# Value projection moved one turn later, with double-buffered front activations, re-dealt shared PSUM banks and finer input loads

A Trainium2 kernel in raw Bass, reviewed for correctness before it was run.

## The reference

~~~python
import numpy as np
import jax
import jax.numpy as jnp
def _softmax(x, axis=-1):
    return jax.nn.softmax(x, axis=axis)
def _gelu(x):
    return jax.nn.gelu(x, approximate=True)
def _silu(x):
    return jax.nn.silu(x)
def _sigmoid(x):
    return jax.nn.sigmoid(x)
def _layernorm(x, axis=-1, eps=1e-05):
    m = jnp.mean(x, axis=axis, keepdims=True)
    v = jnp.var(x, axis=axis, keepdims=True)
    return (x - m) / jnp.sqrt(v + eps)
def _scatter_add(tgt, idx, src, axis=0):
    return tgt.at[idx].add(src)
def _segment_sum(src, seg, n):
    return jax.ops.segment_sum(src, seg, n)
kernel_name = 'mk_xattn_ffn_d1_seqx_r8_0bf208'
def setup_inputs(seed: int=0):
    np.random.seed(seed)
    _w = jnp.asarray
    def _rec_inputs():
        import jax
        import jax.numpy as jnp
        _rk = jax.random.key(seed)
        x = -0.0002928 + 1 * jax.random.normal(jax.random.fold_in(_rk, 1), (64, 64, 128), jnp.float32)
        _lenS = 64 - jax.random.randint(jax.random.fold_in(_rk, 7), (64,), 0, max(1, 64 // 4) + 1, jnp.int32)
        _lenS2 = 64 - jax.random.randint(jax.random.fold_in(_rk, 8), (64,), 0, max(1, 64 // 4) + 1, jnp.int32)
        _ctx_1024P = jax.random.normal(jax.random.fold_in(_rk, 11), (64, 16, 128), jnp.float32)
        _ctx_1024c = jax.random.dirichlet(jax.random.fold_in(_rk, 511), 0.3 * jnp.ones((16,), jnp.float32), (64, 64))
        _ctx_1024t = jnp.einsum('bsk,bkd->bsd', _ctx_1024c, _ctx_1024P)
        _ctx_1024t = _ctx_1024t * jax.lax.rsqrt(jnp.mean(jnp.square(_ctx_1024t)) + 1e-12) * 0.953939
        ctx_1024 = -1.39393e-06 + 0.999914 * (_ctx_1024t + 0.3 * jax.random.normal(jax.random.fold_in(_rk, 611), (64, 64, 128), jnp.float32))
        return (x, ctx_1024)
    x, ctx_1024 = _rec_inputs()
    def _L0_xattn_setup():
        import jax, jax.numpy as jnp
        import numpy as np
        D_MODEL = 128
        N_HEADS = 16
        D_K = D_MODEL // N_HEADS
        key = jax.random.key(seed)
        ks = jax.random.split(key, 12)
        B, S, D = (2, 256, D_MODEL)
        scale = 1.0 / np.sqrt(D)
        inp = {'q': jax.random.normal(ks[0], (B, S, D), jnp.float32), 'k': jax.random.normal(ks[1], (B, S, D), jnp.float32), 'v': jax.random.normal(ks[2], (B, S, D), jnp.float32), 'w_q': jax.random.normal(ks[3], (D, D), jnp.float32) * scale, 'b_q': jax.random.normal(ks[4], (D,), jnp.float32) * scale, 'w_k': jax.random.normal(ks[5], (D, D), jnp.float32) * scale, 'b_k': jax.random.normal(ks[6], (D,), jnp.float32) * scale, 'w_v': jax.random.normal(ks[7], (D, D), jnp.float32) * scale, 'b_v': jax.random.normal(ks[8], (D,), jnp.float32) * scale, 'w_o': jax.random.normal(ks[9], (D, D), jnp.float32) * scale, 'b_o': jax.random.normal(ks[10], (D,), jnp.float32) * scale}
        return inp
    _L0_xattn_all = _L0_xattn_setup()
    _L0_xattn_in = {k: v for k, v in _L0_xattn_all.items() if k in ('w_q', 'b_q', 'w_k', 'b_k', 'w_v', 'b_v', 'w_o', 'b_o')}
    del _L0_xattn_all
    def _L0_ffn_setup():
        import jax, jax.numpy as jnp
        import numpy as np
        import math
        D_IN = 128
        FEATURES = (512, 512, 128)
        BATCH, SEQ = (8, 256)
        def _conn_dense(kernel_bool, x):
            w = jnp.where(kernel_bool, jnp.float32(1.0), jnp.float32(-1.0))
            return x @ w
        key = jax.random.key(seed)
        kx, kk0, kk1, kk2 = jax.random.split(key, 4)
        x = jax.random.normal(kx, (BATCH, SEQ, D_IN), dtype=jnp.float32)
        k0 = jax.random.randint(kk0, (2 * D_IN, FEATURES[0]), 0, 2).astype(jnp.bool_)
        k1 = jax.random.randint(kk1, (FEATURES[0], FEATURES[1]), 0, 2).astype(jnp.bool_)
        k2 = jax.random.randint(kk2, (FEATURES[1], FEATURES[2]), 0, 2).astype(jnp.bool_)
        s0 = jnp.asarray(1.0 / math.sqrt(2 * D_IN), dtype=jnp.float32)
        s1 = jnp.asarray(1.0 / math.sqrt(FEATURES[0]), dtype=jnp.float32)
        s2 = jnp.asarray(1.0 / math.sqrt(FEATURES[1]), dtype=jnp.float32)
        return {'x': x, 'k0': k0, 'k1': k1, 'k2': k2, 's0': s0, 's1': s1, 's2': s2}
    _L0_ffn_all = _L0_ffn_setup()
    _L0_ffn_in = {k: v for k, v in _L0_ffn_all.items() if k in ('k0', 'k1', 'k2', 's0', 's1', 's2')}
    del _L0_ffn_all
    return {'x': x, 'ctx_1024': ctx_1024, 'L0_xattn_w_q': _L0_xattn_in['w_q'], 'L0_xattn_b_q': _L0_xattn_in['b_q'], 'L0_xattn_w_k': _L0_xattn_in['w_k'], 'L0_xattn_b_k': _L0_xattn_in['b_k'], 'L0_xattn_w_v': _L0_xattn_in['w_v'], 'L0_xattn_b_v': _L0_xattn_in['b_v'], 'L0_xattn_w_o': _L0_xattn_in['w_o'], 'L0_xattn_b_o': _L0_xattn_in['b_o'], 'L0_ffn_k0': _L0_ffn_in['k0'], 'L0_ffn_k1': _L0_ffn_in['k1'], 'L0_ffn_k2': _L0_ffn_in['k2'], 'L0_ffn_s0': _L0_ffn_in['s0'], 'L0_ffn_s1': _L0_ffn_in['s1'], 'L0_ffn_s2': _L0_ffn_in['s2']}
def reference(x, ctx_1024, L0_xattn_w_q, L0_xattn_b_q, L0_xattn_w_k, L0_xattn_b_k, L0_xattn_w_v, L0_xattn_b_v, L0_xattn_w_o, L0_xattn_b_o, L0_ffn_k0, L0_ffn_k1, L0_ffn_k2, L0_ffn_s0, L0_ffn_s1, L0_ffn_s2):
    import jax
    import jax.numpy as jnp
    def _L0_xattn_ref(q, k, v, w_q, b_q, w_k, b_k, w_v, b_v, w_o, b_o):
        import jax, jax.numpy as jnp
        import numpy as np
        D_MODEL = 128
        N_HEADS = 16
        D_K = D_MODEL // N_HEADS
        B, S, D = q.shape
        H, Dk = (N_HEADS, D_K)
        def proj(x, w, b):
            y = jnp.einsum('bsd,ed->bse', x, w) + b
            return y.reshape(B, S, H, Dk).transpose(0, 2, 1, 3)
        query = proj(q, w_q, b_q)
        key = proj(k, w_k, b_k)
        value = proj(v, w_v, b_v)
        scores = jnp.einsum('bhqd,bhkd->bhqk', query, key) / jnp.sqrt(jnp.asarray(Dk, query.dtype))
        attn = jax.nn.softmax(scores, axis=-1)
        x = jnp.einsum('bhqk,bhkd->bhqd', attn, value)
        x = x.transpose(0, 2, 1, 3).reshape(B, S, D)
        return jnp.einsum('bsd,ed->bse', x, w_o) + b_o
    def _L0_ffn_ref(x, k0, k1, k2, s0, s1, s2):
        import jax, jax.numpy as jnp
        import numpy as np
        import math
        D_IN = 128
        FEATURES = (512, 512, 128)
        BATCH, SEQ = (8, 256)
        def _conn_dense(kernel_bool, x):
            w = jnp.where(kernel_bool, jnp.float32(1.0), jnp.float32(-1.0))
            return x @ w
        h = jnp.concatenate([x, -x], axis=-1)
        h = s0 * _conn_dense(k0, h)
        h = jax.nn.relu(h) * 2
        h = s1 * _conn_dense(k1, h)
        h = jax.nn.relu(h) * 2
        h = s2 * _conn_dense(k2, h)
        return h
    x = x + _L0_xattn_ref(_layernorm(x, axis=-1), ctx_1024, ctx_1024, L0_xattn_w_q, L0_xattn_b_q, L0_xattn_w_k, L0_xattn_b_k, L0_xattn_w_v, L0_xattn_b_v, L0_xattn_w_o, L0_xattn_b_o)
    x = x + _L0_ffn_ref(_layernorm(x, axis=-1), L0_ffn_k0, L0_ffn_k1, L0_ffn_k2, L0_ffn_s0, L0_ffn_s1, L0_ffn_s2)
    return x
_drawn_inputs = setup_inputs
def setup_inputs(seed=0):
    import zlib
    import numpy as np
    out = dict(_drawn_inputs(seed))
    spreads = {}
    factors = {'L0_xattn_b_q': 2.852, 'L0_xattn_b_k': 8.0}
    for name, (base, spread) in spreads.items():
        noise = np.random.default_rng([zlib.crc32(name.encode()), seed]).standard_normal(out[name].shape)
        drawn = base * np.exp(spread * noise) if base else spread * noise
        out[name] = jnp.asarray(drawn.astype(out[name].dtype))
    for name, factor in factors.items():
        out[name] = (out[name] * factor).astype(out[name].dtype)
    return out
~~~

## The kernel before

This version passed the check below.

~~~python
from contextlib import ExitStack
import concourse.bass as bass
from concourse import mybir
F32 = mybir.dt.float32
F32R = mybir.dt.float32r
U8 = mybir.dt.uint8
U32 = mybir.dt.uint32
ALU = mybir.AluOpType
ACT = mybir.ActivationFunctionType
AX = mybir.AxisListType
P = 128
SEQ = 64
HEADS = 16
DH = P // HEADS
HP = HEADS // 2
G = 4
NB = 4
CH = NB * SEQ
TILES = CH // P
UNITS = 2 * TILES
UH = HEADS // 2
SLOTS = UNITS
FF = 512
FM = FF // P
FT = 2 * FM // 2
VC = DH + 1
OC = 2 * 2 * VC
EPS = 1e-5
SCALE = float(DH) ** -0.5
LAG = 4
MISC = [
    ("front_t", 0, 0), ("out_t1", 3, 1), ("wo", 3, 1), ("qk", 0, 0), ("pv0", 2, 1), ("out_t0", 2, 0),
    ("xn2_t", 3, 1), ("y_t", 4, 0), ("pv1", 2, 1), ("v", 0, 0), ("y", 4, 1),
]
LOADS = [(0, 1, None), (1, 3, None), (3, 8, 1), (8, 16, 2)]
def program(nc, x, ctx_in, w_q, b_q, w_k, b_k, w_v, b_v, w_o, b_o, k0, k1, k2, s0, s1, s2, out):
    chunks = x.shape[0] * x.shape[1] // CH
    turns = chunks + LAG
    x_v = x.rearrange("b s d -> (b s) d").rearrange("(t p) d -> p t d", p=P)
    ctx_v = ctx_in.rearrange("b s d -> (b s) d").rearrange("(t p) d -> p t d", p=P)
    out_v = out.rearrange("b s d -> (b s) d").rearrange("(t p) d -> p t d", p=P)
    q_scr = nc.dram_tensor("q_scr", [2, G, 2, 2, DH * G, CH], F32, kind="Internal").ap()
    k_scr = nc.dram_tensor("k_scr", [2, G, 2, DH * G, CH], F32, kind="Internal").ap()
    def live(c):
        return 0 <= c < chunks
    def misc_lag_bank(name):
        return next((lag, b) for n, lag, b in MISC if n == name)
    def misc_used(name, c):
        lag, bank_no = misc_lag_bank(name)
        turn, place = c + lag, [n for n, _, _ in MISC].index(name)
        return sum(live(t - l) for t in range(turn + 1) for m, (_, l, b) in enumerate(MISC)
                   if b == bank_no and (t < turn or m < place))
    def wait(eng, sem, value):
        if value > 0:
            eng.wait_ge(sem, value)
    with ExitStack() as stack:
        def sb(name, shape, dt=F32):
            return stack.enter_context(nc.sbuf_tensor(name, shape, dt))
        def bank(name):
            return stack.enter_context(nc.psum_tensor(name, [P, 512], F32))
        def sem(name):
            return stack.enter_context(nc.semaphore(name))
        x_all = sb("x_all", [P, chunks * TILES, P])
        ctx_all = sb("ctx_all", [P, chunks * TILES, P])
        xn = sb("xn", [P, TILES, P])
        front = sb("front", [P, 2, CH])
        parts = sb("parts", [P, 2, 2, CH], F32R)
        q_st = [sb(f"q_st{n}", [P, G, NB, 2 * SEQ], F32R) for n in range(2)]
        k_st = [sb(f"k_st{n}", [P, G, 4, CH], F32R) for n in range(2)]
        v_bd = [sb(f"v_bd{n}", [P, NB, HP, 2 * VC]) for n in range(2)]
        row_max = [sb(f"row_max{n}", [P, UH]) for n in range(2)]
        shifted = [sb(f"shifted{n}", [P, UH * SEQ]) for n in range(2)]
        probs = [sb(f"probs{n}", [P, UH // 2, P]) for n in range(UNITS)]
        inv_den = [sb(f"inv_den{n}", [P, HP, 2]) for n in range(TILES)]
        attn = [sb(f"attn{n}", [P, HP, 2, DH]) for n in range(TILES)]
        attn_t = sb("attn_t", [P, CH])
        xn2 = sb("xn2", [P, TILES, P])
        xn2_t = sb("xn2_t", [P, 2, CH], F32R)
        h1 = sb("h1", [P, 2, FM, CH], F32R)
        h2 = sb("h2", [P, 2, FM, CH], F32R)
        y_t = sb("y_t", [P, CH])
        st1, st2 = (sb(f"st{n}", [P, TILES, 6]) for n in (1, 2))
        mv1, mv2 = (sb(f"mv{n}", [P, TILES, 2]) for n in (1, 2))
        ve1, ve2 = (sb(f"ve{n}", [P, TILES]) for n in (1, 2))
        rs1, rs2 = (sb(f"rs{n}", [P, TILES]) for n in (1, 2))
        w_nat = sb("w_nat", [P, 4, P])
        wq_t, wk_t, wv_t, wo_t = (sb(f"{n}_t", [P, P]) for n in ("wq", "wk", "wv", "wo"))
        bq_c, bk_c, bv_c = (sb(f"b{n}_c", [P, 1]) for n in "qkv")
        bo_row = sb("bo_row", [P, P])
        bv_rep = sb("bv_rep", [P, P])
        k0_sb = sb("k0_sb", [P, 2, FF], U8)
        k1_sb = sb("k1_sb", [P, FM, FF], U8)
        k2_sb = sb("k2_sb", [P, FM, P], U8)
        k0_diff = sb("k0_diff", [P, FF])
        w0 = sb("w0", [P, FF], F32R)
        w1 = sb("w1", [P, FM, FF], F32R)
        w2 = sb("w2", [P, FM, P], F32R)
        s_raw = sb("s_raw", [P, 3])
        s_pos, s_neg, s_sgn, s_sgn2, s_nsgn, s_abs = (
            sb(f"s_{n}", [P, 3]) for n in ("pos", "neg", "sgn", "sgn2", "nsgn", "abs"))
        s_01, s_01x4, s_fin = (sb(f"s_{n}", [P, 1]) for n in ("01", "01x4", "fin"))
        ident = sb("ident", [P, P])
        ones = sb("ones", [P, P])
        minus_half = sb("minus_half", [P, TILES])
        score_ps = [bank(f"score_ps{n}") for n in range(2)]
        turned_ps = [bank(f"turned_ps{n}") for n in range(2)]
        ffn_ps = [bank(f"ffn_ps{n}") for n in range(2)]
        misc_ps = [bank(f"misc_ps{n}") for n in range(2)]
        in_w = sem("in_w")
        in_b = sem("in_b")
        in_k = sem("in_k")
        in_s = sem("in_s")
        ones_made = sem("ones_made")
        ident_made = sem("ident_made")
        half_made = sem("half_made")
        k_zeroed = sem("k_zeroed")
        q_zeroed = sem("q_zeroed")
        v_zeroed = sem("v_zeroed")
        v_ones = sem("v_ones")
        scale_step = sem("scale_step")
        w_turned = sem("w_turned")
        w_kept = sem("w_kept")
        bv_made = sem("bv_made")
        bo_made = sem("bo_made")
        bo_kept = sem("bo_kept")
        ffn_w_made = sem("ffn_w_made")
        x_in = [sem(f"x_in{n}") for n in range(len(LOADS))]
        ctx_loaded = [sem(f"ctx_loaded{n}") for n in range(len(LOADS))]
        out_done = sem("out_done")
        q_written, k_written = sem("q_written"), sem("k_written")
        stacks_in = [sem(f"stacks_in{n}") for n in range(2)]
        st1_done, mv1_done, ve1_done, rs1_done, xn_done = (
            sem(n) for n in ("st1_done", "mv1_done", "ve1_done", "rs1_done", "xn_done"))
        x_biased = sem("x_biased")
        front_turned, qk_made, qk_hi, v_made = (
            sem(n) for n in ("front_turned", "qk_made", "qk_hi", "v_made"))
        scores_made, max_made, shift_done, scores_turned, exp_done = (
            sem(n) for n in ("scores_made", "max_made", "shift_done", "scores_turned", "exp_done"))
        pv_made, den_done, attn_turned, wo_made = (
            sem(n) for n in ("pv_made", "den_done", "attn_turned", "wo_made"))
        st2_done, mv2_done, ve2_done, rs2_done, xn2_done = (
            sem(n) for n in ("st2_done", "mv2_done", "ve2_done", "rs2_done", "xn2_done"))
        xn2_turned, xn2_hi = sem("xn2_turned"), sem("xn2_hi")
        ffn_made, ffn_hi, ffn_lo = sem("ffn_made"), sem("ffn_hi"), sem("ffn_lo")
        yt_made, y_made = sem("yt_made"), sem("y_made")
        misc_free = [sem(f"misc_free{n}") for n in range(2)]
        block = stack.enter_context(nc.Block())
        def tile(c, t, n=1):
            return slice(c * TILES + t, c * TILES + t + n)
        def misc_of(name):
            return misc_ps[misc_lag_bank(name)[1]]
        def free_misc(name):
            return misc_free[misc_lag_bank(name)[1]]
        def kept(eng, name, c):
            eng.wait_ge(free_misc(name), misc_used(name, c) + 1)
        def wait_load(eng, sems, c):
            for n, (first, _, _) in enumerate(LOADS):
                if first == c:
                    eng.wait_ge(sems[n], 16)
        def normalise(eng, c, dst, mv, rs, rs_done, done, free):
            eng.wait_ge(rs_done, c + 1)
            wait(eng, free, c)
            for t in range(TILES):
                op = eng.tensor_scalar(dst[:, t, :], x_all[:, c * TILES + t, :], mv[:, t, 0:1], rs[:, t:t + 1], ALU.subtract, ALU.mult)
            op.then_inc(done, 1)
        @block.sync
        def _(sp):
            def load(n):
                first, end, _ = LOADS[n]
                rows = slice(first * TILES, end * TILES)
                sp.dma_start(x_all[:, rows, :], x_v[:, rows, :]).then_inc(x_in[n], 16)
                sp.dma_start(ctx_all[:, rows, :], ctx_v[:, rows, :]).then_inc(ctx_loaded[n], 16)
            load(0)
            for n, w in enumerate((w_q, w_k, w_v, w_o)):
                sp.dma_start(w_nat[:, n, :], w).then_inc(in_w, 16)
            for col, b in ((bq_c, b_q), (bk_c, b_k)):
                sp.dma_start(col[:], b.rearrange("(g h d e) -> h d g e", g=G, h=4, e=1),
                             allow_slow_non_contiguous=True).then_inc(in_b, 16)
            sp.dma_start(bv_c[:], b_v.rearrange("(p e) -> p e", e=1)).then_inc(in_b, 16)
            sp.dma_start(bo_row[:], b_o.partition_broadcast(P)).then_inc(in_b, 16)
            def load_ffn_weights():
                sp.dma_start(k0_sb[:], k0.rearrange("(c p) n -> p c n", p=P)).then_inc(in_k, 16)
                sp.dma_start(k1_sb[:], k1.rearrange("(c p) n -> p c n", p=P)).then_inc(in_k, 16)
                sp.dma_start(k2_sb[:], k2.rearrange("(c p) n -> p c n", p=P)).then_inc(in_k, 16)
                for n, s in enumerate((s0, s1, s2)):
                    sp.dma_start(s_raw[:, n:n + 1], s.partition_broadcast(P)).then_inc(in_s, 16)
            load(1)
            load_ffn_weights()
            def write_parts(n, part):
                for u in range(2):
                    sp.dma_start(q_scr[n, :, part, u], parts[:, 0, part, :].bitcast(F32)).then_inc(q_written, 16)
                sp.dma_start(k_scr[n, :, part], parts[:, 1, part, :].bitcast(F32)).then_inc(k_written, 16)
            def load_stacks(n):
                sp.dma_start(q_st[n][:].bitcast(F32).rearrange("p g b q -> p (g b) q")[:, :, 0:SEQ],
                             q_scr[n].rearrange("h v u (d g) (b q) -> (h v u d) (g b) q", g=G, b=NB)).then_inc(stacks_in[n], 16)
                for h4 in range(4):
                    src = k_scr[n, h4].rearrange("u (d g) t -> (u d) g t", g=G).unsqueeze(0).broadcast_to([2, 2 * DH, G, CH])
                    sp.dma_start(k_st[n][32 * h4:32 * h4 + 32, :, h4, :].bitcast(F32), src).then_inc(stacks_in[n], 16)
            for i in range(turns):
                if live(i):
                    n = i % 2
                    wait(sp, stacks_in[n], 80 * (i // 2))
                    sp.wait_ge(qk_hi, i + 1)
                    write_parts(n, 0)
                    kept(sp, "qk", i)
                    write_parts(n, 1)
                    if i < 2:
                        sp.wait_ge(q_zeroed, i + 1)
                        sp.wait_ge(k_zeroed, i + 1)
                    wait(sp, scores_made, UNITS * (i - 1))
                    sp.wait_ge(q_written, 64 * (i + 1))
                    sp.wait_ge(k_written, 32 * (i + 1))
                    load_stacks(n)
                for n, (_, _, turn) in enumerate(LOADS):
                    if turn == i:
                        load(n)
                if live(i - 4):
                    c = i - 4
                    kept(sp, "y", c)
                    sp.dma_start(out_v[:, tile(c, 0, TILES), :], x_all[:, tile(c, 0, TILES), :]).then_inc(out_done, 16)
            sp.wait_ge(out_done, 16 * chunks)
        @block.tensor
        def _(pe):
            def misc(name, c):
                wait(pe, free_misc(name), misc_used(name, c))
                return misc_of(name)
            def turn(o, col, src, n=TILES):
                for t in range(n):
                    mm = pe.transpose(o[:, col + t * P:col + (t + 1) * P], src[:, t, :], ident[:])
                return mm
            def scores(c, u):
                p, e = divmod(u, 2)
                n = c % 2
                if u == 0:
                    pe.wait_ge(stacks_in[n], 80 * (c // 2 + 1))
                wait(pe, shift_done, UNITS * c + u - 1)
                for j in range(2):
                    g = 2 * e + j
                    q = q_st[n][:].rearrange("p g b q -> p (g b q)")
                    for b in range(2):
                        first = (g * NB + 2 * p) * 2 * SEQ + b * SEQ
                        mm = pe.matmul(score_ps[u % 2][:, j * 4 * SEQ:(j + 1) * 4 * SEQ].rearrange("p (h k) -> p h k", h=4),
                                       q[:, first:first + 2 * SEQ], k_st[n][:, g, :, (2 * p + b) * SEQ:(2 * p + b + 1) * SEQ],
                                       start=(b == 0), stop=(b == 1))
                mm.then_inc(scores_made, 1)
            def turn_scores(c, u):
                pe.wait_ge(shift_done, UNITS * c + u + 1)
                wait(pe, exp_done, UNITS * c + u - 1)
                turn(turned_ps[u % 2], 0, shifted[u % 2][:].rearrange("p (a k) -> p a k", k=P), UH // 2).then_inc(scores_turned, 1)
            def values(c, p):
                pe.wait_ge(exp_done, UNITS * c + 2 * p + 2)
                if p == 0:
                    kept(pe, "v", c)
                o = misc(f"pv{p}", c)
                for hp in range(HP):
                    mm = pe.matmul(o[:, hp * OC:(hp + 1) * OC].rearrange("p (b c) -> p b c", b=2),
                                   probs[2 * p + hp // 4][:, hp % 4, :], v_bd[c % 2][:, 2 * p:2 * p + 2, hp, :], start=True, stop=True)
                mm.then_inc(pv_made, 1)
            def turn_attn(c, p):
                kept(pe, f"pv{p}", c)
                o = misc(f"out_t{p}", c)
                pe.transpose(o[:, 0:P], attn[p][:].rearrange("p a b d -> p (a b d)"), ident[:]).then_inc(attn_turned, 1)
            def project_out(c):
                kept(pe, "out_t0", c)
                kept(pe, "out_t1", c)
                o = misc("wo", c)
                for t in range(TILES):
                    mm = pe.matmul(o[:, t * P:(t + 1) * P], attn_t[:, t * P:(t + 1) * P], wo_t[:], start=True, stop=True)
                mm.then_inc(wo_made, 1)
            def turn_front(c):
                pe.wait_ge(xn_done, c + 1)
                wait_load(pe, ctx_loaded, c)
                o = misc("front_t", c)
                turn(o, 0, xn)
                turn(o, CH, ctx_all[:, tile(c, 0, TILES), :]).then_inc(front_turned, 1)
            def project_qk(c):
                kept(pe, "front_t", c)
                if c == 0:
                    pe.wait_ge(w_kept, 4)
                o = misc("qk", c)
                pe.matmul(o[:, 0:CH], wq_t[:], front[:, 0, :], start=True, stop=True)
                pe.matmul(o[:, CH:2 * CH], wk_t[:], front[:, 1, :], start=True, stop=True).then_inc(qk_made, 1)
            def project_v(c):
                o = misc("v", c)
                w = wv_t[:].rearrange("m (a b d) -> m b a d", b=2, d=DH)
                for n in range(NB):
                    keys = front[:, 1, n * SEQ:(n + 1) * SEQ]
                    for r in range(2):
                        mm = pe.matmul(o[r * SEQ:(r + 1) * SEQ, n * SEQ:(n + 1) * SEQ].rearrange("p (a d) -> p a d", d=DH),
                                       keys, w[:, r], start=True, stop=True)
                mm.then_inc(v_made, 1)
            def layer0(c, f):
                if f == 0:
                    kept(pe, "xn2_t", c)
                    if c == 0:
                        pe.wait_ge(ffn_w_made, 1)
                        pe.wait_ge(bo_kept, 1)
                wait(pe, ffn_lo, FT * c + f - 1)
                for j in range(2):
                    m = 2 * f + j
                    for part in range(2):
                        mm = pe.matmul(ffn_ps[f % 2][:, j * CH:(j + 1) * CH], w0[:, m * P:(m + 1) * P], xn2_t[:, part, :],
                                       start=(part == 0), stop=(part == 1))
                mm.then_inc(ffn_made, 1)
            def layer1(c, f):
                wait(pe, ffn_lo, FT * c + f - 1)
                for j in range(2):
                    m = 2 * (f - 2) + j
                    for k in range(FM):
                        if f == 2 and j == 0 and k == 2:
                            pe.wait_ge(ffn_lo, FT * c + 2)
                        for part in range(2):
                            mm = pe.matmul(ffn_ps[f % 2][:, j * CH:(j + 1) * CH], w1[:, k, m * P:(m + 1) * P], h1[:, part, k, :],
                                           start=(k == 0 and part == 0), stop=(k == FM - 1 and part == 1))
                mm.then_inc(ffn_made, 1)
            def layer2(c):
                pe.wait_ge(ffn_lo, FT * (c + 1))
                o = misc("y_t", c)
                for k in range(FM):
                    for part in range(2):
                        mm = pe.matmul(o[:, 0:CH], w2[:, k, :], h2[:, part, k, :],
                                       start=(k == 0 and part == 0), stop=(k == FM - 1 and part == 1))
                mm.then_inc(yt_made, 1)
            pe.wait_ge(ident_made, 1)
            pe.wait_ge(in_w, 64)
            turn(ffn_ps[0], 0, w_nat, 4).then_inc(w_turned, 1)
            for i in range(turns):
                if live(i - 2):
                    scores(i - 2, 2)
                    turn_scores(i - 2, 1)
                if live(i):
                    turn_front(i)
                if live(i - 3):
                    turn_attn(i - 3, 1)
                if live(i - 4):
                    layer1(i - 4, 2)
                if live(i - 3):
                    project_out(i - 3)
                if live(i):
                    project_qk(i)
                if live(i - 2):
                    scores(i - 2, 3)
                    turn_scores(i - 2, 2)
                    values(i - 2, 0)
                if live(i - 4):
                    layer1(i - 4, 3)
                if live(i - 1):
                    scores(i - 1, 0)
                if live(i - 2):
                    turn_scores(i - 2, 3)
                    turn_attn(i - 2, 0)
                if i == 0:
                    pe.wait_ge(bv_made, 1)
                    pe.matmul(ffn_ps[1][:, 0:P], bv_rep[:], wo_t[:], start=True, stop=True).then_inc(bo_made, 1)
                if live(i - 3):
                    pe.wait_ge(xn2_done, i - 2)
                    turn(misc("xn2_t", i - 3), 0, xn2).then_inc(xn2_turned, 1)
                if live(i - 1):
                    scores(i - 1, 1)
                    turn_scores(i - 1, 0)
                if live(i - 4):
                    layer2(i - 4)
                if live(i - 2):
                    values(i - 2, 1)
                if live(i):
                    project_v(i)
                if live(i - 3):
                    layer0(i - 3, 0)
                if live(i - 4):
                    kept(pe, "y_t", i - 4)
                    turn(misc("y", i - 4), 0, y_t[:].rearrange("p (t d) -> p t d", d=P)).then_inc(y_made, 1)
                if live(i - 3):
                    layer0(i - 3, 1)
        @block.scalar
        def _(act):
            def hi_ffn(c, f):
                h = h1 if f < 2 else h2
                act.wait_ge(ffn_made, FT * c + f + 1)
                m = 2 * (f % 2)
                act.activation(h[:, 0, m:m + 2, :], ffn_ps[f % 2][:].rearrange("p (m t) -> p m t", m=2), ACT.Relu).then_inc(ffn_hi, 1)
            def exp(c, u):
                act.wait_ge(scores_turned, UNITS * c + u + 1)
                wait(act, pv_made, TILES * (c - 1) + u // 2 + 1)
                act.activation(probs[u][:].rearrange("p a q -> p (a q)"), turned_ps[u % 2][:], ACT.Exp, scale=SCALE).then_inc(exp_done, 1)
            def keep_v(c):
                act.wait_ge(v_made, c + 1)
                wait(act, pv_made, TILES * (c - 1))
                if c == 0:
                    act.wait_ge(v_ones, 1)
                src = misc_of("v")[:, 0:NB * SEQ].rearrange("p (b a d) -> p b a d", b=NB, d=DH)
                for r in range(2):
                    rows = slice(r * SEQ, (r + 1) * SEQ)
                    cp = act.copy(v_bd[c % 2][rows, :, :, r * VC:r * VC + DH], src[rows])
                cp.then_inc(free_misc("v"), 1)
            def keep_attn_t(c, p):
                act.wait_ge(attn_turned, TILES * c + p + 1)
                if p == 0:
                    wait(act, wo_made, c)
                act.copy(attn_t[:, p * P:(p + 1) * P], misc_of(f"out_t{p}")[:, 0:P]).then_inc(free_misc(f"out_t{p}"), 1)
            def keep_front(c):
                act.wait_ge(front_turned, c + 1)
                wait(act, v_made, c)
                act.copy(front[:].rearrange("p a t -> p (a t)"), misc_of("front_t")[:]).then_inc(free_misc("front_t"), 1)
            def hi_qk(c):
                act.wait_ge(qk_made, c + 1)
                wait(act, q_written, 64 * c)
                wait(act, k_written, 32 * c)
                if c == 0:
                    act.wait_ge(in_b, 64)
                for n, bias in enumerate((bq_c, bk_c)):
                    op = act.activation(parts[:, n, 0, :], misc_of("qk")[:, n * CH:(n + 1) * CH], ACT.Identity, bias=bias[:, 0:1])
                op.then_inc(qk_hi, 1)
            act.wait_ge(w_turned, 1)
            for n, w in enumerate((wq_t, wk_t)):
                act.copy(w[:].rearrange("p (h d g) -> p g h d", h=4, g=G),
                         ffn_ps[0][:, n * P:(n + 1) * P].rearrange("p (g h d) -> p g h d", g=G, h=4)).then_inc(w_kept, 1)
            for n, w in enumerate((wv_t, wo_t)):
                act.copy(w[:], ffn_ps[0][:, (n + 2) * P:(n + 3) * P]).then_inc(w_kept, 1)
            for i in range(turns):
                if live(i - 2):
                    exp(i - 2, 1)
                if live(i):
                    keep_front(i)
                if live(i - 3):
                    keep_attn_t(i - 3, 1)
                if live(i - 4):
                    hi_ffn(i - 4, 2)
                if live(i):
                    hi_qk(i)
                if live(i - 2):
                    exp(i - 2, 2)
                if live(i - 4):
                    hi_ffn(i - 4, 3)
                if live(i - 2):
                    exp(i - 2, 3)
                    keep_attn_t(i - 2, 0)
                if live(i - 3):
                    act.wait_ge(xn2_turned, i - 2)
                    act.copy(xn2_t[:, 0, :], misc_of("xn2_t")[:, 0:CH]).then_inc(xn2_hi, 1)
                if live(i - 1):
                    exp(i - 1, 0)
                if live(i - 4):
                    act.wait_ge(yt_made, i - 3)
                    act.copy(y_t[:], misc_of("y_t")[:, 0:CH]).then_inc(free_misc("y_t"), 1)
                if live(i):
                    keep_v(i)
                if live(i - 3):
                    hi_ffn(i - 3, 0)
                    hi_ffn(i - 3, 1)
        @block.gpsimd
        def _(pool):
            pool.memset(ones[:], 1.0).then_inc(ones_made, 1)
            pool.wait_ge(ones_made, 1)
            pool.affine_select(out=ident[:], in_=ones[:], compare_op=ALU.is_equal, fill=0.0, base=0,
                               pattern=[[-1, P]], channel_multiplier=1).then_inc(ident_made, 1)
            pool.memset(minus_half[:], -0.5).then_inc(half_made, 1)
            pool.wait_ge(half_made, 1)
            def rstd(c, ve, rs, ve_done, rs_done):
                pool.wait_ge(ve_done, c + 1)
                pool.tensor_tensor(rs[:], ve[:], minus_half[:], ALU.pow).then_inc(rs_done, 1)
            rstd(0, ve1, rs1, ve1_done, rs1_done)
            for n in range(2):
                pool.memset(k_st[n][:].bitcast(U32), 0).then_inc(k_zeroed, 1)
            for i in range(turns):
                if live(i + 1):
                    rstd(i + 1, ve1, rs1, ve1_done, rs1_done)
                if live(i - 3):
                    rstd(i - 3, ve2, rs2, ve2_done, rs2_done)
                if live(i + 1):
                    normalise(pool, i + 1, xn, mv1, rs1, rs1_done, xn_done, front_turned)
                if live(i):
                    if i == 0:
                        pool.wait_ge(bo_kept, 1)
                    pool.wait_ge(xn_done, i + 1)
                    xa = x_all[:, tile(i, 0, TILES), :]
                    pool.tensor_tensor(xa, xa, bo_row[:].unsqueeze(1).broadcast_to([P, TILES, P]), ALU.add).then_inc(x_biased, 1)
        @block.vector
        def _(dve):
            def stats(c, st, mv, ve, st_done, mv_done, ve_done):
                for t in range(TILES):
                    op = dve.bn_stats(st[:, t, :], x_all[:, c * TILES + t, :])
                op.then_inc(st_done, 1)
                dve.wait_ge(st_done, c + 1)
                for t in range(TILES):
                    op = dve.bn_aggr(mv[:, t, :], st[:, t, :])
                op.then_inc(mv_done, 1)
                dve.wait_ge(mv_done, c + 1)
                dve.tensor_scalar(ve[:], mv[:, :, 1], EPS, None, ALU.add).then_inc(ve_done, 1)
            def stats1(c):
                wait_load(dve, x_in, c)
                wait(dve, xn_done, c)
                stats(c, st1, mv1, ve1, st1_done, mv1_done, ve1_done)
            def shift(c, u):
                n = u % 2
                scores = score_ps[n][:].rearrange("p (a k) -> p a k", a=UH)
                dve.wait_ge(scores_made, UNITS * c + u + 1)
                dve.tensor_reduce(row_max[n][:], scores, AX.X, ALU.max).then_inc(max_made, 1)
                dve.wait_ge(max_made, UNITS * c + u + 1)
                wait(dve, scores_turned, UNITS * c + u - 1)
                dve.tensor_tensor(shifted[n][:].rearrange("p (a k) -> p a k", a=UH), scores,
                                  row_max[n][:].unsqueeze(2).broadcast_to([P, UH, SEQ]), ALU.subtract).then_inc(shift_done, 1)
            def lo_ffn(c, f):
                h = h1 if f < 2 else h2
                m = 2 * (f % 2)
                dve.wait_ge(ffn_hi, FT * c + f + 1)
                dve.scalar_tensor_tensor(out=h[:, 1, m:m + 2, :], in0=ffn_ps[f % 2][:].rearrange("p (m t) -> p m t", m=2), scalar=0.0,
                                         in1=h[:, 0, m:m + 2, :].bitcast(F32), op0=ALU.max, op1=ALU.subtract).then_inc(ffn_lo, 1)
            def lo_part(lo, hi, product, bias):
                return dve.scalar_tensor_tensor(out=lo, in0=product, scalar=bias, in1=hi.bitcast(F32), op0=ALU.add, op1=ALU.subtract)
            def normalise_attn(c, p):
                dve.wait_ge(pv_made, TILES * c + p + 1)
                wait(dve, attn_turned, TILES * (c - 1) + p + 1)
                o = misc_of(f"pv{p}")[:, 0:HP * OC].rearrange("p (a b r c) -> p b a r c", a=HP, b=2, r=2)
                for b in range(2):
                    rows = slice(b * SEQ, (b + 1) * SEQ)
                    op = dve.reciprocal(inv_den[p][rows], o[rows, b, :, :, DH])
                op.then_inc(den_done, 1)
                dve.wait_ge(den_done, TILES * c + p + 1)
                for b in range(2):
                    rows = slice(b * SEQ, (b + 1) * SEQ)
                    op = dve.tensor_tensor(attn[p][rows], o[rows, b, :, :, 0:DH],
                                           inv_den[p][rows].unsqueeze(3).broadcast_to([SEQ, HP, 2, DH]), ALU.mult)
                op.then_inc(free_misc(f"pv{p}"), 1)
            def add_attention(c):
                dve.wait_ge(wo_made, c + 1)
                dve.wait_ge(x_biased, c + 1)
                xa = x_all[:, tile(c, 0, TILES), :]
                dve.tensor_tensor(xa, misc_of("wo")[:, 0:CH].rearrange("p (t d) -> p t d", t=TILES), xa, ALU.add).then_inc(free_misc("wo"), 1)
                kept(dve, "wo", c)
                stats(c, st2, mv2, ve2, st2_done, mv2_done, ve2_done)
            def lo_qk(c):
                dve.wait_ge(qk_hi, c + 1)
                for n, bias in enumerate((bq_c, bk_c)):
                    op = lo_part(parts[:, n, 1, :], parts[:, n, 0, :], misc_of("qk")[:, n * CH:(n + 1) * CH], bias[:, 0:1])
                op.then_inc(free_misc("qk"), 1)
            stats1(0)
            normalise(dve, 0, xn, mv1, rs1, rs1_done, xn_done, front_turned)
            for n in range(2):
                dve.memset(v_bd[n][:], 0.0).then_inc(v_zeroed, 1)
            dve.wait_ge(v_zeroed, 2)
            for n in range(2):
                for r in range(2):
                    op = dve.memset(v_bd[n][r * SEQ:(r + 1) * SEQ, :, :, r * VC + DH:r * VC + DH + 1], 1.0)
            op.then_inc(v_ones, 1)
            dve.wait_ge(in_b, 64)
            dve.wait_ge(ones_made, 1)
            dve.tensor_scalar(bv_rep[:], ones[:], bv_c[:, 0:1], None, ALU.mult).then_inc(bv_made, 1)
            def setup_ffn():
                dve.wait_ge(in_s, 48)
                dve.wait_ge(in_k, 48)
                dve.tensor_scalar(s_pos[:], s_raw[:], 0.0, None, ALU.is_gt)
                dve.tensor_scalar(s_neg[:], s_raw[:], 0.0, None, ALU.is_lt).then_inc(scale_step, 1)
                dve.wait_ge(scale_step, 1)
                dve.tensor_tensor(s_sgn[:], s_pos[:], s_neg[:], ALU.subtract)
                dve.tensor_tensor(k0_diff[:], k0_sb[:, 0, :], k0_sb[:, 1, :], ALU.subtract).then_inc(scale_step, 1)
                dve.wait_ge(scale_step, 2)
                dve.tensor_scalar(s_sgn2[:], s_sgn[:], 2.0, None, ALU.mult)
                dve.tensor_scalar(s_nsgn[:], s_sgn[:], -1.0, None, ALU.mult)
                dve.tensor_tensor(s_abs[:], s_raw[:], s_sgn[:], ALU.mult).then_inc(scale_step, 1)
                dve.wait_ge(scale_step, 3)
                dve.tensor_scalar(w0[:], k0_diff[:], s_sgn2[:, 0:1], None, ALU.mult)
                dve.tensor_scalar(w1[:], k1_sb[:], s_sgn2[:, 1:2], s_nsgn[:, 1:2], ALU.mult, ALU.add)
                dve.tensor_scalar(w2[:], k2_sb[:], 2.0, -1.0, ALU.mult, ALU.add)
                dve.tensor_tensor(s_01[:], s_abs[:, 0:1], s_abs[:, 1:2], ALU.mult).then_inc(scale_step, 1)
                dve.wait_ge(scale_step, 4)
                dve.tensor_scalar(s_01x4[:], s_01[:], 4.0, None, ALU.mult).then_inc(scale_step, 1)
                dve.wait_ge(scale_step, 5)
                dve.tensor_tensor(s_fin[:], s_01x4[:], s_raw[:, 2:3], ALU.mult).then_inc(ffn_w_made, 1)
                dve.wait_ge(ffn_w_made, 1)
            for i in range(turns):
                if live(i - 2):
                    shift(i - 2, 2)
                if live(i + 1):
                    stats1(i + 1)
                if live(i - 3):
                    add_attention(i - 3)
                if live(i - 4):
                    lo_ffn(i - 4, 2)
                if live(i):
                    lo_qk(i)
                if i == 0:
                    for n in range(2):
                        dve.memset(q_st[n][:].bitcast(U32), 0).then_inc(q_zeroed, 1)
                if live(i - 2):
                    shift(i - 2, 3)
                if live(i - 3):
                    normalise(dve, i - 3, xn2, mv2, rs2, rs2_done, xn2_done, xn2_turned)
                if live(i - 2):
                    normalise_attn(i - 2, 0)
                if live(i - 1):
                    shift(i - 1, 0)
                if live(i - 4):
                    lo_ffn(i - 4, 3)
                if i == 0:
                    dve.wait_ge(bo_made, 1)
                    dve.tensor_tensor(bo_row[:], ffn_ps[1][:, 0:P], bo_row[:], ALU.add).then_inc(bo_kept, 1)
                    setup_ffn()
                if live(i - 3):
                    dve.wait_ge(xn2_hi, i - 2)
                    lo_part(xn2_t[:, 1, :], xn2_t[:, 0, :], misc_of("xn2_t")[:, 0:CH], 0.0).then_inc(free_misc("xn2_t"), 1)
                if live(i - 1):
                    shift(i - 1, 1)
                if live(i - 2):
                    normalise_attn(i - 2, 1)
                if live(i - 3):
                    lo_ffn(i - 3, 0)
                if live(i - 4):
                    dve.wait_ge(y_made, i - 3)
                    xa = x_all[:, tile(i - 4, 0, TILES), :]
                    dve.scalar_tensor_tensor(out=xa, in0=misc_of("y")[:, 0:CH].rearrange("p (t d) -> p t d", t=TILES), scalar=s_fin[:, 0:1], in1=xa,
                                             op0=ALU.mult, op1=ALU.add).then_inc(free_misc("y"), 1)
                if live(i - 3):
                    lo_ffn(i - 3, 1)
    return nc
_INS = ['x', 'ctx_1024', 'L0_xattn_w_q', 'L0_xattn_b_q', 'L0_xattn_w_k', 'L0_xattn_b_k', 'L0_xattn_w_v', 'L0_xattn_b_v',
        'L0_xattn_w_o', 'L0_xattn_b_o', 'L0_ffn_k0', 'L0_ffn_k1', 'L0_ffn_k2', 'L0_ffn_s0', 'L0_ffn_s1', 'L0_ffn_s2']
def kernel(**inputs):
    import numpy as _np
    import concourse.bacc as _bacc
    from concourse import mybir as _mybir
    from concourse.bass_utils import run_bass_kernel_spmd as _run
    nc = _bacc.Bacc("TRN2", target_bir_lowering=False, num_devices=1)
    arrays, args = {}, []
    for name in _INS:
        a = _np.ascontiguousarray(inputs[name])
        if a.ndim == 0:
            a = a.reshape(1)
        arrays[f"in_{name}_dram"] = a
        args.append(nc.dram_tensor(f"in_{name}_dram", a.shape, _mybir.dt.from_np(a.dtype), kind="ExternalInput").ap())
    shape = tuple(_np.shape(inputs['x']))
    args.append(nc.dram_tensor("out_0_dram", shape, _mybir.dt.float32, kind="ExternalOutput").ap())
    program(nc, *args)
    r = _run(nc, [arrays], core_ids=[0])
    return r.results[0]["out_0_dram"]
~~~

## The change

The change evens out the software pipeline. The value projection of a chunk leaves turn `c` for turn `c + 1`, so the transposed front activations are held in two alternating buffers. The eleven shared PSUM uses are dealt anew over the two `misc_ps` banks. Input loads are cut into five pieces, and one FFN residual step on the vector engine moves behind the step that frees `xn2_t`.

~~~diff
--- before.py
+++ after.py
@@ -28,12 +28,12 @@
 EPS = 1e-5
 SCALE = float(DH) ** -0.5
 LAG = 4
 MISC = [
-    ("front_t", 0, 0), ("out_t1", 3, 1), ("wo", 3, 1), ("qk", 0, 0), ("pv0", 2, 1), ("out_t0", 2, 0),
-    ("xn2_t", 3, 1), ("y_t", 4, 0), ("pv1", 2, 1), ("v", 0, 0), ("y", 4, 1),
+    ("front_t", 0, 1), ("out_t1", 3, 0), ("wo", 3, 0), ("qk", 0, 1), ("pv0", 2, 0), ("out_t0", 2, 0),
+    ("xn2_t", 3, 1), ("v", 1, 0), ("y_t", 4, 0), ("pv1", 2, 1), ("y", 4, 0),
 ]
-LOADS = [(0, 1, None), (1, 3, None), (3, 8, 1), (8, 16, 2)]
+LOADS = [(0, 1, None), (1, 3, None), (3, 5, 0), (5, 10, 1), (10, 16, 2)]
 def program(nc, x, ctx_in, w_q, b_q, w_k, b_k, w_v, b_v, w_o, b_o, k0, k1, k2, s0, s1, s2, out):
     chunks = x.shape[0] * x.shape[1] // CH
     turns = chunks + LAG
     x_v = x.rearrange("b s d -> (b s) d").rearrange("(t p) d -> p t d", p=P)
@@ -62,9 +62,9 @@
             return stack.enter_context(nc.semaphore(name))
         x_all = sb("x_all", [P, chunks * TILES, P])
         ctx_all = sb("ctx_all", [P, chunks * TILES, P])
         xn = sb("xn", [P, TILES, P])
-        front = sb("front", [P, 2, CH])
+        front = [sb(f"front{n}", [P, 2, CH]) for n in range(2)]
         parts = sb("parts", [P, 2, 2, CH], F32R)
         q_st = [sb(f"q_st{n}", [P, G, NB, 2 * SEQ], F32R) for n in range(2)]
         k_st = [sb(f"k_st{n}", [P, G, 4, CH], F32R) for n in range(2)]
         v_bd = [sb(f"v_bd{n}", [P, NB, HP, 2 * VC]) for n in range(2)]
@@ -277,15 +277,15 @@
                 kept(pe, "front_t", c)
                 if c == 0:
                     pe.wait_ge(w_kept, 4)
                 o = misc("qk", c)
-                pe.matmul(o[:, 0:CH], wq_t[:], front[:, 0, :], start=True, stop=True)
-                pe.matmul(o[:, CH:2 * CH], wk_t[:], front[:, 1, :], start=True, stop=True).then_inc(qk_made, 1)
+                pe.matmul(o[:, 0:CH], wq_t[:], front[c % 2][:, 0, :], start=True, stop=True)
+                pe.matmul(o[:, CH:2 * CH], wk_t[:], front[c % 2][:, 1, :], start=True, stop=True).then_inc(qk_made, 1)
             def project_v(c):
                 o = misc("v", c)
                 w = wv_t[:].rearrange("m (a b d) -> m b a d", b=2, d=DH)
                 for n in range(NB):
-                    keys = front[:, 1, n * SEQ:(n + 1) * SEQ]
+                    keys = front[c % 2][:, 1, n * SEQ:(n + 1) * SEQ]
                     for r in range(2):
                         mm = pe.matmul(o[r * SEQ:(r + 1) * SEQ, n * SEQ:(n + 1) * SEQ].rearrange("p (a d) -> p a d", d=DH),
                                        keys, w[:, r], start=True, stop=True)
                 mm.then_inc(v_made, 1)
@@ -355,16 +355,16 @@
                 if live(i - 3):
                     pe.wait_ge(xn2_done, i - 2)
                     turn(misc("xn2_t", i - 3), 0, xn2).then_inc(xn2_turned, 1)
                 if live(i - 1):
+                    project_v(i - 1)
+                if live(i - 1):
                     scores(i - 1, 1)
                     turn_scores(i - 1, 0)
                 if live(i - 4):
                     layer2(i - 4)
                 if live(i - 2):
                     values(i - 2, 1)
-                if live(i):
-                    project_v(i)
                 if live(i - 3):
                     layer0(i - 3, 0)
                 if live(i - 4):
                     kept(pe, "y_t", i - 4)
@@ -398,10 +398,10 @@
                     wait(act, wo_made, c)
                 act.copy(attn_t[:, p * P:(p + 1) * P], misc_of(f"out_t{p}")[:, 0:P]).then_inc(free_misc(f"out_t{p}"), 1)
             def keep_front(c):
                 act.wait_ge(front_turned, c + 1)
-                wait(act, v_made, c)
-                act.copy(front[:].rearrange("p a t -> p (a t)"), misc_of("front_t")[:]).then_inc(free_misc("front_t"), 1)
+                wait(act, v_made, c - 1)
+                act.copy(front[c % 2][:].rearrange("p a t -> p (a t)"), misc_of("front_t")[:]).then_inc(free_misc("front_t"), 1)
             def hi_qk(c):
                 act.wait_ge(qk_made, c + 1)
                 wait(act, q_written, 64 * c)
                 wait(act, k_written, 32 * c)
@@ -437,14 +437,14 @@
                 if live(i - 3):
                     act.wait_ge(xn2_turned, i - 2)
                     act.copy(xn2_t[:, 0, :], misc_of("xn2_t")[:, 0:CH]).then_inc(xn2_hi, 1)
                 if live(i - 1):
+                    keep_v(i - 1)
+                if live(i - 1):
                     exp(i - 1, 0)
                 if live(i - 4):
                     act.wait_ge(yt_made, i - 3)
                     act.copy(y_t[:], misc_of("y_t")[:, 0:CH]).then_inc(free_misc("y_t"), 1)
-                if live(i):
-                    keep_v(i)
                 if live(i - 3):
                     hi_ffn(i - 3, 0)
                     hi_ffn(i - 3, 1)
         @block.gpsimd
@@ -588,17 +588,17 @@
                 if live(i - 2):
                     normalise_attn(i - 2, 0)
                 if live(i - 1):
                     shift(i - 1, 0)
-                if live(i - 4):
-                    lo_ffn(i - 4, 3)
                 if i == 0:
                     dve.wait_ge(bo_made, 1)
                     dve.tensor_tensor(bo_row[:], ffn_ps[1][:, 0:P], bo_row[:], ALU.add).then_inc(bo_kept, 1)
                     setup_ffn()
                 if live(i - 3):
                     dve.wait_ge(xn2_hi, i - 2)
                     lo_part(xn2_t[:, 1, :], xn2_t[:, 0, :], misc_of("xn2_t")[:, 0:CH], 0.0).then_inc(free_misc("xn2_t"), 1)
+                if live(i - 4):
+                    lo_ffn(i - 4, 3)
                 if live(i - 1):
                     shift(i - 1, 1)
                 if live(i - 2):
                     normalise_attn(i - 2, 1)
~~~

## The check

The check is the build for the chip, then a run in the instruction-level simulator with its race detector on. The run must end, and the outputs must be finite and agree with the reference within bounds. The ways it can end:

A. it passes
B. a data race: two accesses to the same memory (SBUF, PSUM or DRAM) that nothing orders, a PSUM bank conflict among them
C. a semaphore race: a wait that different increments can meet, or an increment or clear that is not ordered with a wait and can change what the wait sees
D. deadlock or hang: instructions wait on each other for ever, whether the build finds the cycle, the simulator stops, or the run times out
E. NaN or inf turns up in an output or on the way
F. wrong values: finite, but they differ from the reference by more than the check allows
G. a read of memory that was never written or still holds another tile's data, or an access out of bounds
H. the build refuses the kernel: no space, an operand or instruction that the hardware rules do not allow, or a check of the builder such as low-precision accumulation
I. the chip stops the program with an error

## The review, before the run

**Shared PSUM banks (highest risk).** `misc_used` is right only if the `MISC` order equals the tensor engine's program order.
- The new PE order per turn is front_t, out_t1, wo, qk, pv0, out_t0, xn2_t, v, y_t, pv1, y. The list has the same order.
- `v` has lag 1 and `project_v(i - 1)` runs under `live(i - 1)`, so the counts agree at both ends.
- At the start of turn 5, bank 0 has had 2+2+3+3+4+1+1 = 16 uses. Turn 5 then waits 16, 17, 18, 19, 20, 21, 22 for out_t1, wo, pv0, out_t0, v, y_t, y.
- Bank 1 has had 5+5+2+3 = 15 uses. It waits 15 to 18 for front_t, qk, xn2_t, pv1.
- Each use has exactly one free. ACT frees front_t, out_t0, out_t1, v and y_t. DVE frees wo, qk, pv0, pv1, xn2_t and y.
- PE waits for all earlier frees before each use, so increments from ACT and DVE on one semaphore cannot overtake one another. Every user goes through `misc_of`, `free_misc` or `kept`, so no bank number is left behind. No two engines meet in a bank.

**`front` double buffer (least trusted place).**
- `keep_front(c)` writes `front[c % 2]`, last read by `project_qk(c-2)` and then `project_v(c-2)`. `wait(act, v_made, c - 1)` is met only once `project_v(c-2)` has completed. For c = 0 and 1 there is no earlier reader and the wait is skipped.
- `project_v(c)` reads data that PE already waited for in `project_qk(c)` through `kept(pe, "front_t", c)`. `wv_t` is covered by the `w_kept` wait at c = 0.

**`v_bd`.**
- `keep_v(c)` overwrites the buffer read by `values(c-2, 1)`. `wait(act, pv_made, TILES * (c - 1))` covers exactly that.
- `values(c, 0)` runs in turn c+2 and does `kept(pe, "v", c)`, freed in ACT turn c+1. The ones columns are ordered through `v_ones`, then ACT, then PE.

**Deadlock, traced within turn i.**
- `project_v(i-1)` needs out_t0(i-2) freed by `keep_attn_t(i-2, 0)`. That waits on `wo_made`, which PE posts earlier in the turn.
- ACT `keep_v(i-1)` follows the xn2 copy and precedes `exp(i-1, 0)`. PE issues xn2_t, v, then `turn_scores(i-1, 0)`, the same order.
- `layer2(i-4)` needs v freed and `ffn_lo` at 4(i-3). DVE's `lo_ffn(i-4, 3)` now follows `lo_part`, whose inputs come from PE steps before `layer2`.
- PE reaches xn2_t without needing `lo_ffn(i-4, 3)`, since `layer1(i-4, 3)` asks only for 4(i-4)+2. No cycle appears.
- pv0 now shares bank 0 with wo. It waits for `add_attention(i-3)`, whose `wo_made` PE posted earlier in the turn.
- pv1 waits for `lo_part` to free xn2_t, which precedes `normalise_attn(i-2, 1)` on DVE.

**FFN banks.** The order of `lo_ffn` calls is unchanged, so `ffn_lo` counts keep their meaning. `layer0(i-3, 1)` still waits 4(i-3) before rewriting `ffn_ps[1]`.

**Loads.**
- The five pieces cover 0–1, 1–3, 3–5, 5–10 and 10–16 without gap or overlap. The semaphore lists follow `len(LOADS)`, one semaphore per transfer and tensor.
- Chunk 3 is issued in SP turn 0 and first needed by `stats1(3)` in DVE turn 2. Chunk 5 is issued in turn 1 and needed in turn 4. Chunk 10 is issued in turn 2 and needed in turn 9. No SP wait before these loads depends on that later work.

**Other checks.**
- SP's `kept(sp, "qk", i)` and `kept(sp, "y", c)` follow the new banks.
- `y_t` in SBUF is rewritten only after `yt_made` of the next chunk, which PE posts after transposing the old one.
- The `y_t` accumulation group is alone in its bank. This respects the Trainium skill's PSUM page, by which a starting matmul clears the written-bits of its whole bank over the quadrants it writes.
- SBUF grows by 2 KiB per partition to roughly 150 KiB, below the usable 208 KiB given on the skill's SBUF page.
- Arithmetic, shapes and dtypes are untouched.

Chances: A 90%, B 3%, C 2%, D 3%, E 0.3%, F 0.7%, G 0.4%, H 0.4%, I 0.2%.

Forecast: A.

## The result

The version passed the check.

## Which parts matter

Each of these was run through the same check:

- the change without its part at lines 32 to 35 (from `("front_t", 0, 0), ("out_t1", 3, 1), ("wo", 3, 1), ("qk", 0, 0), ("pv0`) of the kernel before: deadlocked ("DeadlockException: Deadlock detected! / simulate(): machine quiescent with 25 timeline(s) still parked — deadlock: /   core 0 I-2962: parked on SemWait { wait: SyncWait { sync_type: semaphore, id: 137, ant_name: Some("front_turned"), wait_mode: sem_ge_imm, wait_value: Some(2), wait_reg: None }, receive_overhead_ns: 8 }")
- the change without its part at lines 66 to 282 (from `front = sb("front", [P, 2, CH])`) of the kernel before: was refused by the build ("IndexError: too many indices for AP: access pattern is 2-dimensional, but 3 were indexed /   line 632, in kernel: program(nc, *args) /   line 222, in program: @block.tensor")

## Why

The version passed. Two parts were also left out in turn, and both runs failed.

**The `MISC` table (decided by a run).** A PE step that uses a shared bank first does `wait(pe, free_misc(name), misc_used(name, c))`. `misc_used` counts earlier uses from the table's order and lags, so the rows of one bank have to stand in the tensor engine's program order.

With the old table and the rest of the new code, the run deadlocked with a wait parked on `front_turned` at value 2. The left-out lines 32 to 35 also hold `LOADS`, so the old four pieces came back too, but they have no part in the count that explains the hang:
- The old row `("v", 0, 0)` places `v` of chunk 0 in turn 0, so `misc_used("front_t", 1)` is 3: front_t, qk and v of turn 0.
- In PE code order the waiter is `turn_front(1)`, early in turn 1. The holder is `project_v(0)`, later in the same turn, reached through `project_v(i - 1)`.
- Only `keep_front(0)` and `lo_qk(0)` have freed the bank by then, so `misc_free[0]` stops at 2. PE waits for its own later step and `front_turned` stays at 1.
- `keep_front(1)` on ACT and `normalise` of chunk 2 on Pool both need 2. The message does not say which of them it names.

The new row `("v", 1, 0)` has the lag of `project_v(i - 1)`. Its place between `xn2_t` and `y_t` is its place in the PE code. Had the row kept lag 1 but stood after `y_t`, `project_v` in turn 4 would have counted the `y_t` of that turn, which `layer2` issues later on PE: another self-wait (not run).

**The `front` buffers.** `keep_front(c)` writes `front[c % 2]`, last read by `project_v(c - 2)`. The line `wait(act, v_made, c - 1)` is met once that projection has completed. `project_qk(c - 2)` stands earlier in the same PE stream. `project_v(c)` has no wait of its own for the data and needs none, because `kept(pe, "front_t", c)` in `project_qk(c)` came earlier on PE.

Two slips would have broken this (neither run):
- With one buffer and the bound `c - 1`, `keep_front(c)` could overwrite keys that `project_v(c - 1)` still has to read in turn `c`.
- With the bound left at `c`, `keep_front(c)` would wait for `project_v(c - 1)`. On PE that stands after `project_qk(c)`, which waits for `keep_front(c)`: a cycle.

The run without lines 66 to 282 does not test either. It left `front` a single tensor while the `keys` line still indexed `front[c % 2]`, so three indices met a 2-dimensional pattern and the build stopped. It shows that the rename must be complete, not that the second buffer is needed.

**`v_bd`.** `keep_v(c)` now runs in turn `c + 1`. `wait(act, pv_made, TILES * (c - 1))` covers both `values` calls of chunk `c - 2`, the last readers of that buffer. `values(c, 0)` in turn `c + 2` takes `kept(pe, "v", c)`.

**Order across engines.** PE issues the `xn2_t` transposes, then `project_v(i - 1)`, then `turn_scores(i - 1, 0)`. ACT runs the `xn2_t` copy, then `keep_v(i - 1)`, then `exp(i - 1, 0)`: the same order.

**Not settled.** The left-out part restored lags, row order, bank numbers and the old `LOADS` together, so no run shows whether the new deal of banks was needed once the `v` row was right. The five-piece `LOADS` was left out together with the table and not by itself, and the later `lo_ffn(i - 4, 3)` was not left out in any run shown. By reading, the latter keeps the order of `lo_ffn` calls, so the `ffn_lo` counts keep their meaning. No timing is shown.

## On a chip

No run on a chip is shown. By the PSUM page of the Trainium skill, two engines in one bank and quadrant at once raise an error, so a chip run rests on the same semaphores that the race detector accepted, `misc_free`, `scores_made`, `shift_done`, `exp_done` and `ffn_lo` among them. Whether the later value projection saves time there rests on nothing shown.

## The review in hindsight

The forecast was right. The deciding step was to test the sentence "`misc_used` is right only if the `MISC` order equals the tensor engine's program order" against the PE code, including that "`v` has lag 1 and `project_v(i - 1)` runs under `live(i - 1)`". The sentence asks for more than the code does, since `misc_used` filters on the bank and so the order within one bank is what counts. The left-out run broke that match, with the old `LOADS` restored beside it, and hung. The turn 5 totals of 16 and 15 check out when counted again.

The buffer argument, that `wait(act, v_made, c - 1)` "is met only once `project_v(c-2)` has completed", also holds by the code. No run tests that bound.

One small blemish is that the review headed the shared banks "highest risk" and then called the `front` buffers the "least trusted place". The runs show a hang only for the bank table.

## What to carry to other kernels

When bank waits are computed from a hand-kept table of uses, moving a step to another turn means changing its lag, and its row where the order within the bank changes. Count the early trips and one full trip of the new code against the table: a row that places a use too early or too late among the uses of its bank makes the engine wait for a step it has not yet issued. When a consumer moves one turn later, recount the reuse wait of its input buffer, and carry the new buffer index through the allocation, the writer and every reader, since a single tensor left beside a reader with the new index stopped the build here.
